# A change to a kernel

A Trainium2 kernel in Tile. Each change is traced through the code before it is run; then its result is given, and at the end why.

## The inputs

From the reference program:

~~~python
kernel_name = 'mk_gnn_resnorm_d1_gnn_r16_9d0d69'
_drawn_inputs = setup_inputs
def setup_inputs(seed: int=0):
    np.random.seed(seed)
    _w = jnp.asarray
    def _rec_inputs():
        import jax
        import jax.numpy as jnp
        _gk = jax.random.key(seed)
        x = -0.0003713 + 1 * jax.random.normal(jax.random.fold_in(_gk, 1), (6250, 256), jnp.float32)
        src = jax.random.randint(jax.random.fold_in(_gk, 2), (100000,), 0, 6250, jnp.int32)
        dst = jax.random.randint(jax.random.fold_in(_gk, 3), (100000,), 0, 6250, jnp.int32)
        _o = jnp.argsort(dst, stable=True)
        src = src[_o]
        dst = dst[_o]
        return (x, src, dst)
    x, src, dst = _rec_inputs()
    def _L0_gnn_setup():
        import jax, jax.numpy as jnp
        import numpy as np
        N_NODES = 3125
        def _gcn_layer(h_in, W, b, src, dst, norm_edge, n_nodes):
            h = h_in @ W
            msg = h[src] * norm_edge[:, None]
            agg = jax.ops.segment_sum(msg, dst, num_segments=n_nodes)
            return agg + b
        key = jax.random.key(seed)
        ks = jax.random.split(key, 8)
        n, c_in, c_out = (N_NODES, 256, 256)
        hid = 2 * c_out
        E = 50000
        x = jax.random.normal(ks[0], (n, c_in), dtype=jnp.float32)
        edge_index = jax.random.randint(ks[1], (2, E), 0, n, dtype=jnp.int64)
        def glorot(k, fan_in, fan_out):
            s = jnp.sqrt(6.0 / (fan_in + fan_out)).astype(jnp.float32)
            return jax.random.uniform(k, (fan_in, fan_out), jnp.float32, -s, s)
        return {'x': x, 'edge_index': edge_index, 'W1': glorot(ks[2], c_in, hid), 'b1': jnp.zeros((hid,), jnp.float32), 'W2': glorot(ks[3], hid, hid), 'b2': jnp.zeros((hid,), jnp.float32), 'W3': glorot(ks[4], hid, c_out), 'b3': jnp.zeros((c_out,), jnp.float32)}
    _L0_gnn_all = _L0_gnn_setup()
    _L0_gnn_in = {k: v for k, v in _L0_gnn_all.items() if k in ('W1', 'b1', 'W2', 'b2', 'W3', 'b3')}
    del _L0_gnn_all
    return {'x': x, 'src': src, 'dst': dst, 'L0_gnn_W1': _L0_gnn_in['W1'], 'L0_gnn_b1': _L0_gnn_in['b1'], 'L0_gnn_W2': _L0_gnn_in['W2'], 'L0_gnn_b2': _L0_gnn_in['b2'], 'L0_gnn_W3': _L0_gnn_in['W3'], 'L0_gnn_b3': _L0_gnn_in['b3']}
def setup_inputs(seed=0):
    import zlib
    import numpy as np
    out = dict(_drawn_inputs(seed))
    spreads = {'L0_gnn_b1': (0.0, 0.267), 'L0_gnn_b2': (0.0, 0.1), 'L0_gnn_b3': (0.0, 0.1)}
    factors = {'L0_gnn_W1': 8.0}
    for name, (base, spread) in spreads.items():
        noise = np.random.default_rng([zlib.crc32(name.encode()), seed]).standard_normal(out[name].shape)
        drawn = base * np.exp(spread * noise) if base else spread * noise
        out[name] = jnp.asarray(drawn.astype(out[name].dtype))
    for name, factor in factors.items():
        out[name] = (out[name] * factor).astype(out[name].dtype)
    return out
~~~

## The kernel

This version passes the check below. Parts that the changes do not touch are left out, as marked.

~~~python
from collections import deque
from contextlib import ExitStack
import concourse.bass as bass
import concourse.tile as tile
from concourse import mybir
from concourse.bass import ds
from concourse.masks import make_identity
from concourse._compat import with_exitstack
F32 = mybir.dt.float32
F32R = mybir.dt.float32r
BF16 = mybir.dt.bfloat16
I32 = mybir.dt.int32
U8 = mybir.dt.uint8
AF = mybir.ActivationFunctionType
ALU = mybir.AluOpType
DVE = mybir.EngineType.DVE
SP = mybir.EngineType.SP
POOL = mybir.EngineType.Pool
ACT = mybir.EngineType.Activation
P = 128
EPS = 1e-5
Q = 125
KF = 16
CAP = KF * P
GRP = 10
SOON = 2
LATE = 6
HOTS = 4
PIECE = 5
SPLIT_ROWS = (11, 7, 11)
LOANED = 4
RETURN = 6
SHORT = 5
COPIED = 3
ALONE_COPIED = 3
SPARE = 1
COUNTING = 3
FEW = 22
BOTH_FROM = 26
BOTH_LAG = 5
SPLIT = ((0, 0, BOTH_LAG), (1, 2, 8), (3, 4, 9))
EXTRA = 0
TEAM = 3
TEAMS = 4
HOME = 19
MANY = 29
ALONE = 2
G = 5
GB = Q // G
WIDE = 5
EVEN = Q // 16 * 16
def by_rows(queue, tile_rows, dram_rows, store=False):
    for s in (slice(0, EVEN), slice(EVEN, Q)):
        if store:
            queue.dma_start(out=dram_rows[s], in_=tile_rows[s])
        else:
            queue.dma_start(out=tile_rows[s], in_=dram_rows[s])
@with_exitstack
def general_path(ctx: ExitStack, tc: tile.TileContext, x, flat, wts, load_w3, room, out):
    nc = tc.nc
    w1_sb, w2_sb, w3_sb, b1, b2_sb, b3 = wts
    N, C = x.shape
    HID = w1_sb.shape[2]
    EC = flat.shape[1]
    E = flat.shape[0] * EC
    NB = (N + P - 1) // P
    NPAD = NB * P
    NBIN = NB + 1
    LAST = N - (NB - 1) * P
    NCH = (E + NB * (P - 1)) // P
    NST = NCH + 2
    KC = C // P
    KH = HID // P
    const = ctx.enter_context(tc.tile_pool(name="const", bufs=1))
    dram = ctx.enter_context(tc.tile_pool(name="dram", bufs=1, space=bass.MemoryType.DRAM))
    table0 = dram.tile([NPAD, C], F32, name="table0")
    table1 = dram.tile([NPAD, HID], F32, name="table1")
    table2 = dram.tile([NPAD, C], F32, name="table2")
    binned = dram.tile([P * NST, 1], I32, name="binned")
    b1_sb = const.tile([P, HID], F32, name="b1_sb")
    nc.scalar.dma_start(out=b1_sb, in_=bass.AP(tensor=b1.tensor, offset=b1.offset, ap=[[0, P], [1, HID]]))
    b3_sb = const.tile([P, C], F32, name="b3_sb")
    nc.scalar.dma_start(out=b3_sb, in_=bass.AP(tensor=b3.tensor, offset=b3.offset, ap=[[0, P], [1, C]]))
    agg = const.tile([P, NB, HID], F32, name="agg")
    dinv = const.tile([P, NB], F32, name="dinv")
    ident = const.tile([P, P], F32, name="ident")
    make_identity(nc, ident)
    cols_i = const.tile([P, P], I32, name="cols_i")
    nc.gpsimd.iota(cols_i, pattern=[[1, P]], base=0, channel_multiplier=0)
    cols = const.tile([P, P], F32, name="cols")
    nc.vector.tensor_copy(cols, cols_i)
    ones = const.tile([P, P], F32, name="ones")
    nc.vector.memset(ones, 1.0)
    sidx = const.tile([P, NST], I32, name="sidx")
    dlo = const.tile([P, NST], F32, name="dlo")
    blk_of = const.tile([1, NST], I32, name="blk_of")
    with tc.tile_pool(name="edges", bufs=1) as ep, \
            tc.tile_pool(name="scan", bufs=1) as sp, \
            tc.tile_pool(name="xin", bufs=4) as xp, \
            tc.tile_pool(name="ps_small", bufs=1, space=bass.MemoryType.PSUM) as pss:
        both = room[:, :2 * EC].bitcast(I32).rearrange("p (c t) -> p c t", t=2)
        nc.sync.dma_start(out=both, in_=flat)
        src_i = ep.tile([P, EC], I32, name="src_i", tag="e1")
        nc.vector.tensor_copy(src_i, both[:, :, 0])
        dst_i = ep.tile([P, EC], I32, name="dst_i", tag="e0")
        nc.vector.tensor_copy(dst_i, both[:, :, 1])
        pad = ep.tile([P, NST], I32, name="pad", tag="g0")
        nc.gpsimd.memset(pad, N * 256 + P)
        nc.sync.dma_start(out=binned.rearrange("(p g) o -> p (g o)", p=P), in_=pad)
        upper = ep.tile([P, P], F32, name="upper")
        part_i = ep.tile([P, 1], I32, name="part_i")
        nc.gpsimd.iota(part_i, pattern=[[0, 1]], base=0, channel_multiplier=1)
        part = ep.tile([P, 1], F32, name="part")
        nc.vector.tensor_copy(part, part_i)
        nc.vector.tensor_scalar(upper, cols, part, None, op0=ALU.is_gt)
        upper_eq = ep.tile([P, P], F32, name="upper_eq")
        nc.vector.tensor_scalar(upper_eq, cols, part, None, op0=ALU.is_ge)
        blk_i = ep.tile([P, EC], I32, name="blk_i", tag="e2")
# ... lines 119 to 125 left out
        cnt = ep.tile([P, NBIN], F32, name="cnt")
        for b in range(NBIN):
            eq = sp.tile([P, EC], BF16, name="eq")
            nc.vector.tensor_scalar(eq, blk, float(b), None, op0=ALU.is_equal, op1=ALU.add,
                                    accum_out=cnt[:, b:b + 1])
        tot_ps = pss.tile([P, NBIN], F32, name="tot_ps")
        nc.tensor.matmul(tot_ps, lhsT=ones, rhs=cnt, start=True, stop=True)
        tot_i = ep.tile([P, NBIN], I32, name="tot_i")
        nc.vector.tensor_scalar(tot_i, tot_ps, float(P - 1), None, op0=ALU.add)
        nch_i = ep.tile([P, NBIN], I32, name="nch_i")
        nc.vector.tensor_single_scalar(nch_i, tot_i, 7, op=ALU.logical_shift_right)
        nch = ep.tile([P, NBIN], F32, name="nch")
        nc.vector.tensor_copy(nch, nch_i)
        end = ep.tile([P, NBIN], F32, name="end")
        nc.vector.tensor_tensor_scan(end, ones[:, :NBIN], nch, 0.0, op0=ALU.mult, op1=ALU.add)
        first = ep.tile([P, NBIN], F32, name="first")
        nc.vector.tensor_sub(first, end, nch)
        before_ps = pss.tile([P, NBIN], F32, name="before_ps")
        nc.tensor.matmul(before_ps, lhsT=upper, rhs=cnt, start=True, stop=True)
        base = ep.tile([P, NBIN], F32, name="base")
        nc.vector.tensor_scalar(base, first, float(P), -1.0, op0=ALU.mult, op1=ALU.add)
        off = ep.tile([P, NBIN], F32, name="off")
# ... lines 148 to 150 left out
        for b in range(NBIN):
            mask = sp.tile([P, EC], I32, name="mask")
            nc.vector.tensor_scalar(mask, blk, float(b), None, op0=ALU.is_equal)
            rank = sp.tile([P, EC], F32, name="rank")
            nc.vector.tensor_tensor_scan(rank, ones[:, 0:1].to_broadcast([P, EC]), mask, off[:, b:b + 1], op0=ALU.mult, op1=ALU.add)
            nc.vector.copy_predicated(pos, mask, rank)
        pos_i = ep.tile([P, EC], I32, name="pos_i", tag="e0")
        nc.vector.tensor_copy(pos_i, pos)
        chunk_i = ep.tile([P, EC], I32, name="chunk_i", tag="e1")
        nc.vector.tensor_single_scalar(chunk_i, pos_i, 7, op=ALU.logical_shift_right)
        row_i = ep.tile([P, EC], I32, name="row_i", tag="e2")
# ... lines 162 to 170 left out
        totc_ps = pss.tile([NB, 1], F32, name="totc_ps")
        nc.tensor.matmul(totc_ps, lhsT=cnt[:, :NB], rhs=ones[:, 0:1], start=True, stop=True)
        totc_i = ep.tile([NB, 1], I32, name="totc_i")
        nc.vector.tensor_scalar(totc_i, totc_ps, float(P - 1), None, op0=ALU.add)
        nchc_i = ep.tile([NB, 1], I32, name="nchc_i")
        nc.vector.tensor_single_scalar(nchc_i, totc_i, 7, op=ALU.logical_shift_right)
        nchc = ep.tile([NB, 1], F32, name="nchc")
        nc.vector.tensor_copy(nchc, nchc_i)
        endc_ps = pss.tile([NB, 1], F32, name="endc_ps")
        nc.tensor.matmul(endc_ps, lhsT=upper_eq[:NB, :NB], rhs=nchc, start=True, stop=True)
        endc = ep.tile([NB, 1], F32, name="endc")
        nc.vector.tensor_copy(endc, endc_ps)
        chunk_no = ep.tile([NB, NST], I32, name="chunk_no", tag="g1")
        nc.gpsimd.iota(chunk_no, pattern=[[1, NST]], base=0, channel_multiplier=0)
        ended = ep.tile([NB, NST], F32, name="ended")
        nc.vector.tensor_scalar(ended, chunk_no, endc, None, op0=ALU.is_ge)
        for c0 in range(0, NST, 512):
            c1 = min(NST, c0 + 512)
            bo_ps = pss.tile([1, 512], F32, name="bo_ps")
            nc.tensor.matmul(bo_ps[:, :c1 - c0], lhsT=ones[:NB, 0:1], rhs=ended[:, c0:c1], start=True, stop=True)
            nc.vector.tensor_scalar(blk_of[:, c0:c1], bo_ps[:, :c1 - c0], float(NB - 1), None, op0=ALU.min)
        J = max(j for j in range(1, 25) if EC % j == 0)
        cols_b = ep.tile([P, P], BF16, name="cols_b")
        nc.vector.tensor_copy(cols_b, cols)
        lo_b = ep.tile([P, EC], BF16, name="lo_b")
        nc.vector.tensor_copy(lo_b, lo_i)
        blk_b = ep.tile([P, EC], BF16, name="blk_b")
        nc.vector.tensor_copy(blk_b, blk)
        deg_ps = pss.tile([P, NB], F32, name="deg_ps")
# ... lines 200 to 211 left out
        deg = ep.tile([P, NB], F32, name="deg")
        nc.vector.tensor_scalar(deg, deg_ps, 1.0, None, op0=ALU.add)
        root = ep.tile([P, NB], F32, name="root")
        nc.scalar.activation(root, deg, AF.Sqrt)
        nc.vector.reciprocal(dinv, root)
        real = ep.tile([P, 1], F32, name="real")
        nc.vector.tensor_scalar(real, part, float(LAST), None, op0=ALU.is_lt)
        nc.vector.tensor_mul(dinv[:, NB - 1:NB], dinv[:, NB - 1:NB], real)
        for b in range(NB):
            n = min(P, N - b * P)
            x_t = xp.tile([P, C], F32, name="x_t")
# ... lines 223 to 227 left out
        got = ep.tile([P, NST], I32, name="got", tag="g0")
        nc.sync.dma_start(out=got, in_=binned.rearrange("(p g) o -> p (g o)", p=P))
        nc.vector.tensor_single_scalar(sidx, got, 8, op=ALU.logical_shift_right)
        got_lo = ep.tile([P, NST], I32, name="got_lo", tag="g1")
# ... lines 232 to 234 left out
    onehot = ctx.enter_context(tc.tile_pool(name="onehot", bufs=6))
    work = ctx.enter_context(tc.tile_pool(name="work", bufs=2))
    small = ctx.enter_context(tc.tile_pool(name="small", bufs=4))
    ps_acc = ctx.enter_context(tc.tile_pool(name="ps_acc", bufs=4, space=bass.MemoryType.PSUM))
    ps_tr = ctx.enter_context(tc.tile_pool(name="ps_tr", bufs=2, space=bass.MemoryType.PSUM))
    ps_mm = ctx.enter_context(tc.tile_pool(name="ps_mm", bufs=2, space=bass.MemoryType.PSUM))
    AHEAD = 3
    def aggregate(table, width):
        accs = {}
        def sums(g):
            row = rows[g % len(rows)]
            nc.gpsimd.indirect_dma_start(
                out=row[:, :width], out_offset=None, in_=table,
                in_offset=bass.IndirectOffsetOnAxis(ap=sidx[:, g:g + 1], axis=0))
            hot = onehot.tile([P, P], F32, name="hot")
            nc.vector.tensor_scalar(hot, cols, dlo[:, g:g + 1], None, op0=ALU.is_equal)
            acc = ps_acc.tile([P, HID], F32, name="acc")
            nc.tensor.matmul(acc[:, :width], lhsT=hot, rhs=row[:, :width], start=True, stop=True)
            block = nc.values_load(blk_of[0:1, g:g + 1], engines=[DVE], min_val=0, max_val=NB - 1,
                                   skip_runtime_bounds_check_because="a count of ended bins, clamped to NB - 1")
            accs[g] = acc, block
# ... lines 256 to 263 left out
    def transposed(b, width):
        k_n = width // P
        z = work.tile([P, HID], F32, name="z")
        nc.scalar.activation(z[:, :width], agg[:, b, :width], AF.Copy, scale=dinv[:, b:b + 1])
        zt_ps = ps_tr.tile([P, KH, P], F32, name="zt_ps")
        for k in range(k_n):
            nc.tensor.transpose(zt_ps[:, k, :], z[:, k * P:(k + 1) * P], ident)
        zt = work.tile([P, KH, P], F32, name="zt")
        nc.vector.tensor_copy(zt[:, :k_n], zt_ps[:, :k_n])
        return zt
    aggregate(table0, C)
    for b in range(NB):
        zt = transposed(b, C)
        y_ps = ps_mm.tile([P, HID], F32, name="mm")
        for k in range(KC):
            nc.tensor.matmul(y_ps, lhsT=zt[:, k, :], rhs=w1_sb[:, k, :], start=(k == 0), stop=(k == KC - 1))
        y = work.tile([P, HID], F32, name="y")
# ... lines 281 to 285 left out
    for b in range(NB):
        zt = transposed(b, HID)
        ht_ps = ps_mm.tile([P, KH, P], F32, name="mm")
# ... lines 289 to 292 left out
        ht = work.tile([P, KH, P], F32, name="ht")
        for f in range(KH):
            nc.scalar.activation(ht[:, f, :], ht_ps[:, f, :], AF.Relu, bias=b2_sb[:, f:f + 1])
        u_ps = ps_mm.tile([P, HID], F32, name="mm")
# ... lines 297 to 301 left out
    eps = const.tile([P, 1], F32, name="eps")
    nc.vector.memset(eps, EPS)
    for b in range(NB):
        n = min(P, N - b * P)
        xr = work.tile([P, C], F32, name="xr")
        nc.sync.dma_start(out=xr[:n], in_=x[b * P:b * P + n, :])
        y = work.tile([P, HID], F32, name="y")
        nc.vector.scalar_tensor_tensor(y[:n, :C], agg[:n, b, :C], dinv[:n, b:b + 1], b3_sb[:n],
                                       op0=ALU.mult, op1=ALU.add)
        r = work.tile([P, C], F32, name="r")
        nc.vector.scalar_tensor_tensor(r[:n], y[:n, :C], 0.0, xr[:n], op0=ALU.max, op1=ALU.add)
        stats = small.tile([P, nc.vector.BN_STATS_DIM], F32, name="stats")
        nc.vector.bn_stats(stats[:n], r[:n])
        mv = small.tile([P, nc.vector.BN_AGGR_DIM], F32, name="mv")
        nc.vector.bn_aggr(mv[:n], stats[:n])
        sd = small.tile([P, 1], F32, name="sd")
        nc.scalar.activation(sd[:n], mv[:n, 1:2], AF.Sqrt, bias=eps[:n])
        rs = small.tile([P, 1], F32, name="rs")
        nc.vector.reciprocal(rs[:n], sd[:n])
        o = work.tile([P, C], F32, name="o")
        nc.vector.tensor_scalar(o[:n], r[:n], mv[:n, 0:1], rs[:n], op0=ALU.subtract, op1=ALU.mult)
        nc.scalar.dma_start(out=out[b * P:b * P + n, :], in_=o[:n])
def rows_of(room, g):
    at = g // 10 * 2560 % room.shape[1]
    return room[:Q, at:at + 2560].rearrange("p (b c) -> p b c", b=10)
@with_exitstack
def sorted_path(ctx: ExitStack, tc: tile.TileContext, x, edges, starts, found, wts, biases, room, late, out):
# ... lines 329 to 333 left out
    N, C = x.shape
    HID = w1_sb.shape[2]
    EC = d.shape[1]
    NB = N // Q
    KC = C // P
    KH = HID // P
    NG = NB // GRP
    CUTS = NB // PIECE
    const = ctx.enter_context(tc.tile_pool(name="sconst", bufs=1))
    dram = ctx.enter_context(tc.tile_pool(name="sdram", bufs=1, space=bass.MemoryType.DRAM))
    tables = [dram.tile([N + 1, w], F32, name=f"tab{i}") for i, w in enumerate((C, HID, C))]
    both_halves = dram.tile([N + 1, 2 * C], F32, name="both")
    kept = dram.tile([MANY, Q, NB * Q], U8, name="kept")
    all_parts = const.tile([P, NB, 2 * C], F32R, name="parts")
    parts = all_parts[:Q]
    src = const.tile([P, NB, KF], I32, name="ssrc")
    dlo = const.tile([P, NB, KF + 1], F32, name="sdlo")
    rest = const.tile([P, NG, 2], I32, name="rest")
    dinv = const.tile([Q, NB], F32, name="sdinv")
    NW = -(-MANY * GB // Q)
    slots = const.tile([P, NW, 2, Q], BF16, name="slots")
    ps_mat = ctx.enter_context(tc.tile_pool(name="sps_mat", bufs=1, space=bass.MemoryType.PSUM))
    mat_bank = ps_mat.tile([P, HID], F32, name="mat_ps")
    win_bank = ps_mat.tile([P, HID], F32, name="win_ps")
    ident_r = const.tile([P, P], F32R, name="ident_r")
    ident = ident_r.bitcast(F32)
    cols = const.tile([P, P], F32, name="scols")
    loops = const.tile([P, P], U8, name="loops")
    own0 = const.tile([Q, 1], F32, name="own0")
    scratch = w2_sb.rearrange("p k n -> p (k n)")
    held, idle = {}, {}
    def free(name, bank=None):
        held[name] -= 1
        if name in idle:
            idle[name].append(bank)
    def take(name, most):
        while held.get(name, 0) >= most:
            yield 1
        held[name] = held.get(name, 0) + 1
    common = deque([win_bank])
    early_copy = [None]
    def one_of_common(left):
        while len(common) <= left:
            yield 1
        return common.popleft()
    seen = 0
    def all_windows():
        nonlocal seen
        for t in range(NW):
            yield from windows(t)
            seen += 1
# ... lines 385 to 443 left out
    with tc.tile_pool(name="sdeg1", bufs=1) as dp1, tc.tile_pool(name="sdeg", bufs=2) as dp, \
            tc.tile_pool(name="ps_deg", bufs=2, space=bass.MemoryType.PSUM) as psd:
        ed = dp1.tile([P, NB, KF, 2], I32, name="ed")
        last_x = dp1.tile([P, GRP * C], F32, name="last_x")[:Q].rearrange("p (b c) -> p b c", b=GRP)
        def load_edges(eng, queue, blocks):
            for b in blocks:
                at = nc.values_load(starts[0:1, b:b + 1], engines=[eng], min_val=0, max_val=edges.shape[0] - CAP,
                                    skip_runtime_bounds_check_because="a count of edges, behind which CAP more places are filled")
                with nc.allow_non_contiguous_dma(reason="a run of edges over the partitions"):
                    queue.dma_start(out=ed[:, b], in_=edges[ds(at, CAP), :].rearrange("(p j) t -> p j t", p=P))
        def x_of(g):
            return last_x if g == NB - GRP else rows_of(room, g)
        VS = Q + 1
        same = dp1.tile([P, P], F32, name="same")
        keys_i = dp1.tile([P, G * NB], I32, name="keys_i")
        base_i = dp1.tile([P, NB], I32, name="base_i")
        low_i = dp1.tile([P, 2], I32, name="slow_i")
        low = dp1.tile([P, 2], F32, name="slow")
        ones_b = dp1.tile([P, 1], BF16, name="ones_b")
        step = dp1.tile([P, Q], F32, name="step")
        eps = const.tile([P, 1], F32, name="seps")
        zero = dp1.tile([1, HID], F32, name="szero")
        keys = const.tile([P, G * NB], BF16, name="keys")
        own_i = dp1.tile([Q, 1], I32, name="sown_i")
        member = dp1.tile([P, NB], BF16, name="member")
        hot_rest = dp1.tile([P, NG, Q], BF16, name="hot_rest")
        def numbers():
            nc.gpsimd.iota(low_i, pattern=[[-P, 2]], base=0, channel_multiplier=1)
            nc.gpsimd.iota(base_i, pattern=[[Q, NB]], base=0, channel_multiplier=0)
            nc.gpsimd.iota(keys_i, pattern=[[1, G * NB]], base=0, channel_multiplier=0)
            make_identity(nc, same)
            nc.gpsimd.iota(own_i, pattern=[[0, 1]], base=0, channel_multiplier=G)
            nc.gpsimd.memset(ones_b, 1.0)
            nc.gpsimd.memset(eps, EPS)
            nc.gpsimd.memset(zero, 0.0)
            nc.vector.tensor_copy(low, low_i)
        def beyond():
            behind = dp1.tile([P, NB], F32, name="behind")
            nc.vector.tensor_sub(behind, ends, more)
            here = dp1.tile([P, NB], F32, name="here")
# ... lines 484 to 487 left out
            place = dp1.tile([P, NG], F32, name="place")
            nc.vector.reduce_sum(place, behind.rearrange("p (g b) -> p g b", b=GRP), axis=mybir.AxisListType.X)
            place_i = dp1.tile([P, NG], I32, name="place_i")
# ... lines 491 to 495 left out
        def rest_counted():
            of = dlo[:, :, KF]
            nc.vector.tensor_tensor(of.rearrange("p (g b) -> p g b", b=GRP), rest[:, :, 1:2].to_broadcast([P, NG, GRP]),
                                    base_i.rearrange("p (g b) -> p g b", b=GRP), op=ALU.subtract)
            nc.vector.tensor_single_scalar(member, of, 0.0, op=ALU.is_ge)
            nc.vector.scalar_tensor_tensor(member, of, float(Q), member, op0=ALU.is_lt, op1=ALU.mult)
            node = dp1.tile([P, NB], F32, name="node")
            nc.vector.tensor_mul(node, of, member)
            nodes = dp1.tile([P, NG], F32, name="nodes")
            nc.vector.reduce_sum(nodes, node.rearrange("p (g b) -> p g b", b=GRP), axis=mybir.AxisListType.X)
            nc.vector.tensor_tensor(hot_rest, cols[:, :Q].unsqueeze(1).to_broadcast([P, NG, Q]),
                                    nodes.unsqueeze(2).to_broadcast([P, NG, Q]), op=ALU.is_equal)
        def counted(g):
# ... lines 509 to 511 left out
            near = dp.tile([P, 2, GRP, KF], BF16, name="near")
# ... lines 513 to 515 left out
            full = dp.tile([P, GRP, VS], BF16, name="sfull")
            nc.vector.tensor_tensor(full, every, dlo[:, gs, KF - 1:KF].to_broadcast([P, GRP, VS]), op=ALU.is_gt)
            begun = dp.tile([P, GRP, VS], BF16, name="begun")
            nc.vector.tensor_tensor(begun, every, dlo[:, gs, 0:1].to_broadcast([P, GRP, VS]), op=ALU.is_gt)
            part_ps = psd.tile([VS, GRP, KF], F32, name="part_ps")
            full_ps = psd.tile([VS, GRP], F32, name="full_ps")
# ... lines 522 to 528 left out
            below = dp.tile([VS, GRP, KF], F32, name="sbelow")
            nc.vector.tensor_scalar(below, part_ps, low[:VS, 1:2], None, op0=ALU.is_lt)
            n_part = dp.tile([VS, GRP], F32, name="n_part")
            nc.vector.reduce_sum(n_part, below, axis=mybir.AxisListType.X)
            n_below = dp.tile([VS, GRP], F32, name="n_below")
            nc.vector.scalar_tensor_tensor(n_below, full_ps, float(KF), n_part, op0=ALU.mult, op1=ALU.add)
            deg_ps = psd.tile([Q, GRP], F32, name="sdeg_ps")
            nc.tensor.matmul(deg_ps, lhsT=step[:VS, :], rhs=n_below, start=True, stop=False)
            nc.tensor.matmul(deg_ps, lhsT=hot_rest[:, g // GRP, :], rhs=member[:, gs], start=False, stop=True)
            root = dp.tile([Q, GRP], F32, name="sroot")
# ... lines 539 to 551 left out
        def in_parts(g):
            gs = slice(g, g + GRP)
            nc.scalar.copy(parts[:, gs, :C], x_of(g))
            nc.vector.tensor_sub(parts[:, gs, C:], x_of(g), parts[:, gs, :C].bitcast(F32))
# ... lines 556 to 575 left out
            def search():
                nonlocal idle_slots
                if idle_slots > 0:
                    idle_slots -= 1
                else:
                    idle_slots = next(searches) // 2
# ... lines 582 to 596 left out
    MW = -(-NB * Q // 4 // 8) * 8
    places = made, *used = [room[:Q, n * MW:(n + 1) * MW].bitcast(U8)[:, :NB * Q].rearrange("p (k v) -> p k v", v=Q)
                            for n in range(3)]
    HW = -(-WIDE * (Q + G * NB) // 2 // 4) * 4
# ... lines 601 to 612 left out
    onehot = ctx.enter_context(tc.tile_pool(name="sonehot", bufs=3))
    work = ctx.enter_context(tc.tile_pool(name="swork", bufs=2))
    small = ctx.enter_context(tc.tile_pool(name="ssmall", bufs=4))
# ... lines 616 to 618 left out
    pieces = one.enter_context(tc.tile_pool(name="spieces", bufs=5))
    def split_rows_of(stack, name, i, width):
        pool = stack.enter_context(tc.tile_pool(name=name, bufs=1))
        return deque(pool.tile([P, 2 * width], F32R, name=f"halves{n}") for n in range(SPLIT_ROWS[i]))
    split = split_rows_of(one, "sfirst_split", 0, C)
    nc.sync.dma_start(out=b1_sb, in_=bass.AP(tensor=b1.tensor, offset=b1.offset, ap=[[0, P], [1, HID]]))
    ps_cols = ctx.enter_context(tc.tile_pool(name="sps_cols", bufs=1, space=bass.MemoryType.PSUM))
    near = ps_cols.tile([P, 512], F32, name="near_cols")
    near_cols = near[:, :G * NB]
    nc.vector.tensor_copy(near_cols, keys)
    ps_sum = ctx.enter_context(tc.tile_pool(name="sps_sum", bufs=1, space=bass.MemoryType.PSUM))
    accs = [ps_sum.tile([P, HID], F32, name=f"sacc{n}") for n in range(3)]
    mm_bank = ps_sum.tile([P, HID], F32, name="smm")
    tr_bank = ps_sum.tile([P, HID], F32, name="str")
    common += accs + [mm_bank, tr_bank, mat_bank]
    def counts(blocks, places, rush=0, at_once=False):
        def bank_for_pair():
            if at_once:
                return common.popleft() if len(common) > SPARE and len(full) < COUNTING else None
            if held.get("tr", 0) == 0:
                held["tr"] = 1
                return tr_bank
        def bank_back(bank):
            if at_once:
                common.append(bank)
            else:
                cooling.append(ticks + SOON)
        def compared(out, numbers):
            shape = list(out.shape)
            nc.vector.tensor_tensor(out, near_cols[:, :shape[2]].unsqueeze(1).to_broadcast(shape),
                                    numbers.unsqueeze(2).to_broadcast(shape), op=ALU.is_equal)
        hot = {}
# ... lines 651 to 653 left out
        def oldest_copied():
            if full:
                copied(full[0][0])
                return True
# ... lines 658 to 729 left out
    def carved(words):
        nonlocal cut
        cut += words
        assert cut <= tail.shape[1]
        return tail[:, cut - words:cut]
    RING = 3
# ... lines 736 to 750 left out
        def fetch_counts(g, c):
            for n, b in enumerate(groups[g]):
                by_rows(nc.sync, team_used[c // 2 % 2][n].rearrange("p k v -> p (k v)"), kept[b][:, c * PIECE * Q:(c + 2) * PIECE * Q])
        def next_counts(g, c):
            if c + 2 < CUTS:
                fetch_counts(g, c + 2)
            elif g + 1 < len(groups):
                fetch_counts(g + 1, c + 2 - CUTS)
        def load(p):
            if 2 * p < len(units):
                k = units[2 * p][1]
                by_rows(nc.sync, streamed[p % RING], tables[1][k * Q:(k + 2) * Q, :].rearrange("(b p) c -> p b c", p=Q))
        def piece(g, c, n):
            nc.scalar.copy(team_pieces[(g * CUTS + c) % 2][n], team_used[c // 2 % 2][n][:, c % 2 * PIECE:(c % 2 + 1) * PIECE, :])
            if c % 2 and n == TEAM - 1:
                next_counts(g, c - 1 + 2)
        def half(u, h):
            if u < len(units):
                to, row = both_parts[u % 3], streamed[u // 2 % RING][:, u % 2, :]
                if h == 0:
                    nc.scalar.copy(to[:, :HID], row)
                else:
                    nc.vector.tensor_sub(to[:, HID:], row, to[:, :HID].bitcast(F32))
# ... lines 774 to 845 left out
        def converted(c):
            split.rotate(-1)
            piece = split[-1][:Q, :PIECE * Q].rearrange("p (k v) -> p k v", v=Q)
            nc.scalar.copy(piece, made[:, c * PIECE:(c + 1) * PIECE, :])
            return piece
# ... lines 851 to 860 left out
    def fetch_first():
        by_rows(nc.sync, made.rearrange("p k v -> p (k v)"), kept[many[0]])
        yield 1
    def fetch(b, chunk):
        by_rows(nc.sync, used[len(there) % 2].rearrange("p k v -> p (k v)"), kept[b])
        there.append(chunk)
    team_ended = [None]
    def layer(i, width, gathered, dense, after, rows, first=0, spacing=1.0, extras=(), filler=None):
# ... lines 869 to 872 left out
        idle.update(acc=accs[:2] if i == 1 else list(accs), acc_d=[mm_bank, win_bank, mat_bank])
# ... lines 874 to 888 left out
        def go_fixed(chunk):
            for item in list(fixed):
                if item[0] <= chunk:
                    wait = next(item[1], None)
                    if wait is None:
                        fixed.remove(item)
                    else:
                        item[0] = chunk + wait
        def go(chunk):
            for item in list(going):
                if item[0] <= chunk + late:
                    wait = next(item[1], None)
                    if wait is None:
                        going.remove(item)
                    else:
                        item[0] = chunk + late + min(wait, item[2])
        def need(chunk, name, most):
            nonlocal late
            while held.get(name, 0) >= most:
                late += 1
                go(chunk)
            held[name] = held.get(name, 0) + 1
        def sum_bank(name, most):
            nonlocal late
            if i == 0:
                while not common:
                    if early_copy[0]():
                        break
                    late += 1
                    go(chunk)
                return common.popleft()
            need(now, name, most)
            return idle[name].pop(0)
        def ended(chunk, b, acc, bank="acc"):
            most = LATE if chunk < total - 2 * KF else 1
            going.append([chunk + late + min((3, SOON, LATE)[i], most), after(b, acc, bank), most])
            for item in going:
                item[2] = most
        team_ended[0] = lambda b, acc, bank: ended(now, b, acc, bank)
        hots = []
        def more_hots():
            c0 = len(hots) * HOTS
            n = min(HOTS, len(gathered) * (KF + 1) - c0)
            if n > 0:
                at = gathered[0] * (KF + 1) + c0
                hot = onehot.tile([P, HOTS, Q], F32R, name="shot")
                nc.vector.tensor_tensor(hot[:, :n], near_cols[:, :Q].unsqueeze(1).to_broadcast([P, n, Q]),
                                        dlo.rearrange("p b j -> p (b j)")[:, at:at + n].unsqueeze(2).to_broadcast([P, n, Q]),
                                        op=ALU.is_equal)
                hots.append(hot)
        def converted(m, c):
            piece = pieces.tile([Q, PIECE, Q], F32R, name="piece")
            convert = nc.vector.tensor_copy if i == 2 and c % 4 == 1 else nc.scalar.copy
            made_or_read = places[m % len(places)] if i == 0 else used[m % 2] if m else made
            convert(piece, made_or_read[:, c * PIECE:(c + 1) * PIECE, :])
            return piece
# ... lines 945 to 947 left out
        def of_both(c):
            n, b, _ = items[c]
            return i == 0 and (n * GRP if b is None else b) >= BOTH_FROM
        def halved(c):
            return 0 <= c < total and items[c][1] is not None and i > 0
        acc = None
        of_ten, to_split = {}, {}
        ten_halves = split.popleft() if i == 1 else None
        shared, rows = rows[:2], rows[2:]
        def gather(c):
            nonlocal turn
            n, b, j = items[c]
            table = both_halves if of_both(c) else tables[i]
            if (i, b, j) == (0, BOTH_FROM, BOTH_LAG + 1):
                hot_stores.appendleft(late_hot_room)
            if b is None:
                row, at = split.popleft() if of_both(c) else shared[n % 2], rest[:, n, 0:1]
                of_ten[n] = row
                if i == 1:
                    to_split[c + SPLIT[i][2] + 1] = n
            elif of_both(c):
                row, at = split.popleft(), src[:, b, j:j + 1]
                split_rows[c] = row
            else:
                row, at = rows[turn % len(rows)], src[:, b, j:j + 1]
                (landed if i > 0 else split_rows)[c] = row
                turn += 1
            nc.gpsimd.indirect_dma_start(out=row, out_offset=None, in_=table,
                                         in_offset=bass.IndirectOffsetOnAxis(ap=at, axis=0))
        def product(c):
            nonlocal acc
            n, b, j = items[c]
            if b is None:
                return
            if j == 0:
                acc = sum_bank("acc", 2 if i == 1 else 3)
                if i != 1:
                    nc.tensor.matmul(acc[:Q], lhsT=ident_r[:Q, :Q], rhs=parts[:, b], start=True, stop=False)
            if i == 1 and j == KF - LATE:
                by_rows(nc.sync, own_row, tables[1][b * Q:(b + 1) * Q, :])
            several = [(j, split_rows.pop(c))]
            if j == KF - 1:
                several.append((KF, of_ten[b // GRP]))
            for k, row in several:
                at = n * (KF + 1) + k
                if at % HOTS == 0:
                    more_hots()
                hot = hots[at // HOTS][:, at % HOTS]
                if row.dtype != F32R:
                    hot = hot.bitcast(F32)
                size = min(row.shape[1], HID)
                for c0 in range(0, row.shape[1], size):
                    nc.tensor.matmul(acc[:Q, :size], lhsT=hot, rhs=row[:, c0:c0 + size], start=(i == 1 and k == c0 == 0),
                                     stop=(k == KF and c0 + size == row.shape[1]))
            halves = several[0][1]
            if i == 1 and halves in loaned:
                on_loan.remove(halves)
            if halves.dtype == F32R and (returning is None or halves not in loaned):
                split.append(halves)
            if j == KF - 1:
                if i == 1:
                    nc.scalar.activation(own_row, own_row, AF.Copy, scale=dinv[:, b:b + 1])
                ended(now, b, acc)
        ahead = 4 if i == 2 else 2
        bank = "acc_d" if i == 2 else "acc"
        with tc.manual_schedule():
            more_hots()
            to_sum = 0
            for chunk in range(total + (SHORT if i == 1 else lag)):
# ... lines 1017 to 1045 left out
                while done < until:
                    m, k = divmod(done, NB)
                    if k == 0:
                        if chunk < total - 1 and (len(there) <= m or there[m] > chunk):
                            break
                        assert len(there) > m
# ... lines 1052 to 1054 left out
                    if k % PIECE == 0:
                        while len(got) < min(len(dense) * CUTS, done // PIECE + 1 + ahead):
                            n, c = divmod(len(got), CUTS)
                            if n > m and (len(there) <= n or there[n] > chunk):
                                break
                            got.append(converted(n, c))
                    nc.tensor.matmul(acc_d[:Q], lhsT=got[done // PIECE][:, k % PIECE, :], rhs=parts[:, k],
                                     start=(k == 0), stop=(k == NB - 1))
                    done += 1
                    if k == NB - 1:
                        finished += 1
                        ended(chunk, dense[m], acc_d, bank)
            assert not [item for item in fixed if item[1] is not team_work]
            while going:
                late += 1
                go(chunk)
                if i == 0:
                    next(team_work)
                if filler is not None:
                    next(filler, None)
            while filler is not None and begun % PIECE:
                next(filler)
    def transposed(z, width, got, bank):
        zt_ps = bank[:, :KH * Q].rearrange("p (k v) -> p k v", v=Q)
        for k in range(width // P):
            nc.tensor.transpose(zt_ps[:, k, :], z[:, k * P:(k + 1) * P], ident[:Q, :Q])
        free("zs")
        got.append(zt_ps)
    def after1(b, acc, bank):
        got = []
        yield from take("zs", 2)
        zs = work.tile([Q, HID], F32, name="szs")
        nc.scalar.activation(zs[:, :C], acc[:Q, C:], AF.Copy, scale=dinv[:, b:b + 1])
        yield 1
        nc.vector.scalar_tensor_tensor(zs[:, :C], acc[:Q, :C], dinv[:, b:b + 1], zs[:, :C], op0=ALU.mult, op1=ALU.add)
        common.append(acc)
        yield SOON + 2
        turns = yield from one_of_common(0)
        transposed(zs, C, got, turns)
        yield SOON + 2
        yield from take("zt", 2)
# ... lines 1096 to 1107 left out
        y = work.tile([Q, HID], F32, name="st")
        nc.vector.tensor_add(y, y_ps, b1_sb[:Q])
        common.append(bank)
        yield 1
        nc.scalar.activation(y, y, AF.Relu, scale=dinv[:, b:b + 1])
        by_rows(nc.sync, y, tables[1][b * Q:(b + 1) * Q, :], store=True)
    def after2(b, acc, bank):
        got = []
        soon = SOON + 2
        if bank == "acc":
            yield from take("zs", 2)
            zs = work.tile([Q, HID], F32, name="szs")
            nc.vector.scalar_tensor_tensor(zs, acc[:Q], dinv[:, b:b + 1], own_row, op0=ALU.mult, op1=ALU.add)
            yield SOON
            transposed(zs, HID, got, acc)
            yield soon
        else:
            yield from take(f"sum{b % TEAM}", 1)
            zs = team_sums[b % TEAM]
            nc.vector.tensor_scalar(zs, acc[:Q], dinv[:, b:b + 1], None, op0=ALU.mult)
            free(bank, acc)
            yield SOON
            while now < steps(TEAM * TEAMS) - 2 * KF and (len(couple) != 1 or held.get("turn", 0)):
                yield 1
        yield from take("turn", 1)
# ... lines 1133 to 1139 left out
        else:
            yield from take("win", 1)
            zt_ps = win_bank[:, :KH * Q].rearrange("p (k v) -> p k v", v=Q)
            for k in range(KH):
                nc.tensor.transpose(zt_ps[:, k, :], zs[:, k * P:(k + 1) * P], ident[:Q, :Q])
            free(f"sum{b % TEAM}")
            yield SOON
# ... lines 1147 to 1158 left out
        for f2 in range(0, KH, each):
# ... lines 1160 to 1170 left out
            for _ in range(2):
                if now < steps(TEAM * TEAMS) - 4 * KF and held.get("acc", 0) < 2 and not any(held.get(f"sum{t}", 0) for t in range(TEAM)):
                    yield 1
            for f in range(each):
# ... lines 1175 to 1189 left out
        u = work.tile([Q, HID], F32, name="st").rearrange("p (h c) -> p h c", h=2)
# ... lines 1191 to 1194 left out
        for to, h in runs:
            n = to.stop - to.start
            nc.vector.tensor_tensor(u[:, h], u_ps[:, h], dinv[:, to].unsqueeze(2).to_broadcast([Q, n, C]), op=ALU.mult)
        free("win")
        for to, h in runs:
            by_rows(nc.sync, u[:, h], tables[2][to.start * Q:to.stop * Q, :].rearrange("(h p) c -> p h c", p=Q), store=True)
            if not teams_done and to.stop > HOME:
                waiting.extend(range(to.start, to.stop))
            else:
                nc.scalar.copy(parts[:, to, :C], u[:, h])
        here = [(to, h) for to, h in runs if to.start not in waiting]
        yield SOON
        for to, h in here:
            nc.vector.tensor_sub(parts[:, to, C:], u[:, h], parts[:, to, :C].bitcast(F32))
    def after3(b, acc, bank):
        yield from take("y", 2)
# ... lines 1211 to 1213 left out
        y = work.tile([Q, HID], F32, name="szs")[:, :C]
        nc.vector.scalar_tensor_tensor(y, acc[:Q, :C], dinv[:, b:b + 1], b3_sb[:Q], op0=ALU.mult, op1=ALU.add)
        nc.vector.scalar_tensor_tensor(y, acc[:Q, C:], dinv[:, b:b + 1], y, op0=ALU.mult, op1=ALU.add)
        free(bank, acc)
        yield LATE
        r_o = work.tile([Q, HID], F32, name="st")
# ... lines 1220 to 1222 left out
        stats = small.tile([Q, nc.vector.BN_STATS_DIM], F32, name="sstats")
        nc.vector.bn_stats(stats, r)
        mv = small.tile([Q, nc.vector.BN_AGGR_DIM], F32, name="smv")
        nc.vector.bn_aggr(mv, stats)
        sd = small.tile([Q, 1], F32, name="ssd")
        nc.scalar.activation(sd, mv[:, 1:2], AF.Sqrt, bias=eps[:Q])
        yield SOON
        rs = small.tile([Q, 1], F32, name="srs")
        nc.vector.reciprocal(rs, sd)
        nc.vector.tensor_scalar(o, r, mv[:, 0:1], rs, op0=ALU.subtract, op1=ALU.mult)
        free("y")
        by_rows(nc.scalar, o, out[b * Q:(b + 1) * Q, :], store=True)
    now = 0
    few, many, every = list(range(FEW)), list(range(MANY)), list(range(NB))
    def both_stored(first):
        for b in (*range(first, NB, GRP // 2), *range(0, first, GRP // 2)):
            to = slice(b, b + GRP // 2)
            by_rows(nc.sync, parts[:, to].bitcast(F32),
                    both_halves[b * Q:(b + GRP // 2) * Q, :].rearrange("(b p) c -> p b c", p=Q), store=True)
            yield 5
    def steps(b):
        return (NB - b) * KF + NG - b // GRP
    def other_parts():
        for g in (0, GRP):
            for h in range(0, GRP, PIECE):
                gs = slice(g + h, g + h + PIECE)
                held_x = x_of(g)[:, h:h + PIECE]
                nc.scalar.copy(parts[:, gs, :C], held_x)
                yield 1
                nc.vector.tensor_sub(parts[:, gs, C:], held_x, parts[:, gs, :C].bitcast(F32))
                yield 1
    team_work = teams([every[g * TEAM:(g + 1) * TEAM] for g in range(TEAMS)])
    first = 16
    spacing = 15.0
    layer(0, C, every[FEW:], few, after1, first_rows, first, spacing, [(0, other_parts()), (2, both_stored(2 * GRP)), (0, searches), (1, counts(many[:FEW + EXTRA], places, GB, True)), (0, team_work)])
    assert len(common) == 7 - len(team_banks)
    def last_weights():
        load_w2()
        load_w3()
        yield 1
    one.close()
    two = early.enter_context(ExitStack())
    pairs = two.enter_context(tc.tile_pool(name="slate_pairs", bufs=1))
    hot_stores = deque(pairs.tile([P, WIDE * (Q + G * NB)], BF16, name=f"hot_pair{n}") for n in range(2))
    split = split_rows_of(two, "swide_split", 1, HID)
    split += loaned
    own_row = two.enter_context(tc.tile_pool(name="sown_row", bufs=1)).tile([P, HID], F32, name="own_row")[:Q]
    gap = (steps(TEAM * TEAMS) - 60) // (MANY - FEW - EXTRA)
    layer(1, HID, every[TEAM * TEAMS:], [], after2, wide_rows,
          extras=[(5, last_weights()), (0, team_work), (20, home())]
          + [(10 + gap * n, counts([b], (made,))) for n, b in enumerate(many[FEW + EXTRA:])]
          + [(steps(TEAM * TEAMS) - 2 * KF, fetch_first())], filler=ahead_of_time())
    assert begun % PIECE == 0
# ... lines 1276 to 1278 left out
    b3_sb = ctx.enter_context(tc.tile_pool(name="slate_bias", bufs=1)).tile([P, C], F32, name="sb3")
    nc.sync.dma_start(out=b3_sb, in_=bass.AP(tensor=b3.tensor, offset=b3.offset, ap=[[0, P], [1, C]]))
    pieces = ctx.enter_context(tc.tile_pool(name="slate_pieces", bufs=6))
# ... lines 1282 to 1285 left out
def kernel_body(ctx: ExitStack, tc: tile.TileContext, x, edges, dst, w1, b1, w2, b2, w3, b3, out):
    nc = tc.nc
    N, C = x.shape
    HID = w1.shape[1]
    NB = N // Q
    NT = NB + 1
    EC = (edges.shape[0] - CAP) // P
    KC = C // P
    KH = HID // P
    flat = edges[:P * EC, :].rearrange("(p c) t -> p c t", p=P)
    wpool = ctx.enter_context(tc.tile_pool(name="weights", bufs=1))
    w13 = wpool.tile([P, KC * HID], F32, name="w13")
    w1_sb = w13.rearrange("p (k n) -> p k n", n=HID)
    w3_sb = w13.rearrange("p (k n) -> p k n", n=C)
    w2_sb = wpool.tile([P, KH, HID], F32, name="w2_sb")
    b2_sb = wpool.tile([P, KH], F32, name="b2_sb")
    room = wpool.tile([P, 40 * C], F32, name="room")
    d = wpool.tile([P, EC], F32, name="d")
    nxt = wpool.tile([P, 1], F32, name="nxt")
    ones = wpool.tile([P, 1], F32, name="fones")
    starts = wpool.tile([1, NT], I32, name="starts")
    other = wpool.tile([1, 1], I32, name="other")
    line = wpool.tile([P, NT], F32, name="line")
    more = wpool.tile([P, NB], F32, name="more")
    ends = wpool.tile([P, NB], F32, name="ends")
    with tc.tile_pool(name="find", bufs=1) as fp, \
            tc.tile_pool(name="ps_find", bufs=1, space=bass.MemoryType.PSUM) as psf:
        d_i = fp.tile([P, EC], I32, name="d_i")
        next_i = fp.tile([P, 1], I32, name="next_i")
        far_i = fp.tile([P, EC], I32, name="far_i")
        def load_x(queue, to, g):
            by_rows(queue, to, x[g * Q:(g + GRP) * Q, :].rearrange("(b p) c -> p b c", p=Q))
        def late_w():
            with nc.allow_non_contiguous_dma(reason="one bias per partition"):
                nc.sync.dma_start(out=b2_sb, in_=b2.rearrange("(k p) -> p k", p=P))
            nc.sync.dma_start(out=w1_sb, in_=w1.rearrange("(k p) n -> p k n", p=P))
        def load_w2():
            nc.sync.dma_start(out=w2_sb, in_=w2.rearrange("(k p) n -> p k n", p=P))
        def load_w3():
            nc.sync.dma_start(out=w3_sb, in_=w3.rearrange("(k p) n -> p k n", p=P))
        thr_i = fp.tile([P, NT], I32, name="thr_i")
        thr = fp.tile([P, NT], F32, name="thr")
        own_i = fp.tile([NT, 1], I32, name="own_i")
        own = fp.tile([NT, 1], F32, name="own_thr")
        ident = fp.tile([P, P], F32, name="fident")
        within = fp.tile([P, NB], F32, name="within")
        warm = fp.tile([1, 1], F32, name="warm")
        with tc.manual_schedule():
# ... lines 1334 to 1351 left out
            full = fp.tile([P, NT], F32, name="full")
            nc.vector.tensor_scalar(full, thr, nxt, None, op0=ALU.is_gt)
            sel = fp.tile([P, NT], F32, name="sel")
            nc.vector.scalar_tensor_tensor(sel, thr, d[:, 0:1], full, op0=ALU.is_gt, op1=ALU.subtract)
            half = (EC + 1) // 2
            row_ps = [psf.tile([NT, half], F32, name=f"row_ps{h}") for h in range(2)]
            tot_ps = psf.tile([NT, 2], F32, name="ftot_ps")
# ... lines 1359 to 1363 left out
            falls = fp.tile([P, 2, EC], F32, name="falls")
# ... lines 1365 to 1367 left out
            parts = fp.tile([NT, 2], F32, name="parts")
            for h in range(2):
                c0, c1 = h * half, min(EC, (h + 1) * half)
                below = fp.tile([NT, half], F32, name=f"below{h}")
                nc.vector.tensor_scalar(below[:, :c1 - c0], row_ps[h][:, :c1 - c0], own, None, op0=ALU.is_lt, op1=ALU.add,
                                        accum_out=parts[:, h:h + 1])
            tot = fp.tile([NT, 2], F32, name="ftot")
            nc.vector.tensor_copy(tot, tot_ps)
            in_row = fp.tile([NT, 1], F32, name="in_row")
            nc.vector.scalar_tensor_tensor(in_row, parts[:, 0:1], parts[:, 1:2], tot[:, 1:2], op0=ALU.add, op1=ALU.mult)
            at = fp.tile([NT, P], F32, name="at")
            nc.vector.scalar_tensor_tensor(at, tot[:, 0:1].to_broadcast([NT, P]), float(EC),
                                           in_row.to_broadcast([NT, P]), op0=ALU.mult, op1=ALU.add)
            line_ps = psf.tile([P, NT], F32, name="line_ps")
            nc.tensor.matmul(line_ps, lhsT=at, rhs=ident[:NT, :NT], start=True, stop=True)
            bad = fp.tile([P, 1], F32, name="bad")
            nc.vector.reduce_sum(bad, falls, axis=mybir.AxisListType.XY)
            bad_ps = psf.tile([1, 1], F32, name="bad_ps")
# ... lines 1386 to 1388 left out
            length = fp.tile([P, NB], F32, name="length")
# ... lines 1390 to 1392 left out
            over = fp.tile([1, NB], F32, name="over")
            n_over = fp.tile([1, 1], F32, name="n_over")
# ... lines 1395 to 1405 left out
_INS = ["x", "edges", "dst", "L0_gnn_W1", "L0_gnn_b1", "L0_gnn_W2", "L0_gnn_b2", "L0_gnn_W3", "L0_gnn_b3"]
def kernel(**inputs):
# ... lines 1408 to 1424 left out
    for name in _INS:
        a = arrays[name]
        feeds[f"in_{name}"] = a
        args.append(nc.dram_tensor(f"in_{name}", a.shape, mybir.dt.from_np(a.dtype), kind="ExternalInput").ap())
    args.append(nc.dram_tensor("out_0", inputs["x"].shape, F32, kind="ExternalOutput").ap())
# ... lines 1430 to 1434 left out
~~~

## The check

Each version is built for the chip and then run in the instruction-level simulator with its race detector on. The run must end, and the outputs must be finite and agree with the reference within bounds. A version can fail by a data race, a semaphore race, a deadlock, NaN or inf, wrong values, a read of memory that it has not written, or a refusal by the build. The simulator fills memory that was never written with NaN and refuses most reads of bytes that still belong to an earlier tile. Tile gives a tile its slot at its first write; tiles of one tag take their slots in the order in which the code first writes them, while other ready work may be reordered; a deadlock over slots is found when the kernel is built.

## Change 1, to the kernel above

~~~diff
--- before.py
+++ after.py
@@ -36,7 +36,7 @@
 SPARE = 1
 COUNTING = 3
 FEW = 22
-BOTH_FROM = 26
+BOTH_FROM = 24
 BOTH_LAG = 5
 SPLIT = ((0, 0, BOTH_LAG), (1, 2, 8), (3, 4, 9))
 EXTRA = 0
@@ -950,7 +950,7 @@
             return i == 0 and (n * GRP if b is None else b) >= BOTH_FROM
         def halved(c):
             return 0 <= c < total and items[c][1] is not None and i > 0
-        acc = None
+        acc = own_product = None
         of_ten, to_split = {}, {}
         ten_halves = split.popleft() if i == 1 else None
         shared, rows = rows[:2], rows[2:]
@@ -975,13 +975,14 @@
             nc.gpsimd.indirect_dma_start(out=row, out_offset=None, in_=table,
                                          in_offset=bass.IndirectOffsetOnAxis(ap=at, axis=0))
         def product(c):
-            nonlocal acc
+            nonlocal acc, own_product
             n, b, j = items[c]
             if b is None:
                 return
             if j == 0:
                 acc = sum_bank("acc", 2 if i == 1 else 3)
-                if i != 1:
+                own_product = i == 2 or i == 0 and b < BOTH_FROM
+                if own_product:
                     nc.tensor.matmul(acc[:Q], lhsT=ident_r[:Q, :Q], rhs=parts[:, b], start=True, stop=False)
             if i == 1 and j == KF - LATE:
                 by_rows(nc.sync, own_row, tables[1][b * Q:(b + 1) * Q, :])
@@ -997,7 +998,7 @@
                     hot = hot.bitcast(F32)
                 size = min(row.shape[1], HID)
                 for c0 in range(0, row.shape[1], size):
-                    nc.tensor.matmul(acc[:Q, :size], lhsT=hot, rhs=row[:, c0:c0 + size], start=(i == 1 and k == c0 == 0),
+                    nc.tensor.matmul(acc[:Q, :size], lhsT=hot, rhs=row[:, c0:c0 + size], start=(not own_product and k == c0 == 0),
                                      stop=(k == KF and c0 + size == row.shape[1]))
             halves = several[0][1]
             if i == 1 and halves in loaned:
@@ -1084,9 +1085,15 @@
         got = []
         yield from take("zs", 2)
         zs = work.tile([Q, HID], F32, name="szs")
-        nc.scalar.activation(zs[:, :C], acc[:Q, C:], AF.Copy, scale=dinv[:, b:b + 1])
-        yield 1
-        nc.vector.scalar_tensor_tensor(zs[:, :C], acc[:Q, :C], dinv[:, b:b + 1], zs[:, :C], op0=ALU.mult, op1=ALU.add)
+        if b < BOTH_FROM:
+            nc.scalar.activation(zs[:, :C], acc[:Q, C:], AF.Copy, scale=dinv[:, b:b + 1])
+            yield 1
+            nc.vector.scalar_tensor_tensor(zs[:, :C], acc[:Q, :C], dinv[:, b:b + 1], zs[:, :C], op0=ALU.mult, op1=ALU.add)
+        else:
+            nc.vector.tensor_tensor(zs, acc[:Q], parts[:, b].bitcast(F32), op=ALU.add)
+            nc.scalar.activation(zs[:, C:], zs[:, C:], AF.Copy, scale=dinv[:, b:b + 1])
+            yield 1
+            nc.vector.scalar_tensor_tensor(zs[:, :C], zs[:, :C], dinv[:, b:b + 1], zs[:, C:], op0=ALU.mult, op1=ALU.add)
         common.append(acc)
         yield SOON + 2
         turns = yield from one_of_common(0)
@@ -1239,7 +1246,7 @@
             to = slice(b, b + GRP // 2)
             by_rows(nc.sync, parts[:, to].bitcast(F32),
                     both_halves[b * Q:(b + GRP // 2) * Q, :].rearrange("(b p) c -> p b c", p=Q), store=True)
-            yield 5
+            yield 2
     def steps(b):
         return (NB - b) * KF + NG - b // GRP
     def other_parts():
~~~

### Trace

1. The hunks, in order.
 - `BOTH_FROM` goes from 26 to 24. It steers `of_both`, the `late_hot_room` hand-over and, newly, `product` and `after1`.
 - `own_product` is a new closure variable of `layer`, declared `nonlocal` in `product`.
 - The identity matmul of `parts[:, b]` into `acc` is dropped in layer 0 for b >= 24.
 - The `start` flag of the gathered matmuls becomes `not own_product and k == c0 == 0`.
 - `after1` gets a second branch for b >= 24: a vector add of `acc[:Q]` and `parts[:, b]` into all of `zs`, a scalar scale in place on the upper half, and a vector combine.
 - `both_stored` yields 2 instead of 5.

2. Item numbering in layer 0. `every[FEW:]` is blocks 22 to 49, and `steps(22)` is 28*16 + 5 - 2 = 451, so 448 edge steps and 3 "ten" items (groups 2, 3, 4). The ten of group 2 comes first, so block 22 starts at item 1, block 24 at 33 and block 26 at 65. The first read of `both_halves` thus moves from about chunk 65 to about chunk 33. The exact call of `gather` lies in left-out lines.

3. Is `both_halves` fully stored, in traced order, before item 33 reads it? `both_stored(20)` starts at chunk 2 and takes b = 20, 25, ..., 45, 0, 5, 10, 15: ten stores. With `item[0] = chunk + wait` and a wait of 2, they fall at chunks 2, 4, ..., 20. The old spacing put the last at 47, which would have been too late for 33. The new last store at 20 precedes 33 by 13 chunks, against 18 before. The gather is traced after the stores and gets a dependency on them, so slow DMA only delays it. The shorter yield closes this.

4. Are the stored `parts` written by then? `other_parts` starts at chunk 0: blocks 0-4 copied at 0 and subtracted at 1, 5-9 at 2 and 3, 10-14 at 4 and 5, 15-19 at 6 and 7. Their stores are at 14, 16, 18 and 20. Blocks 20 to 49 are stored at 2 to 12 (formerly 2 to 27). Their writer is `in_parts`. For group 40 it reads `last_x`, which lives in the `sdeg1` pool that ends before the layer, so that group is written earlier. `other_parts` names only groups 0 and 10, which leaves 20 and 30 to `in_parts` too. The call lines are left out, but the old store of group 20 at chunk 2 already relied on them.

5. Ten rows. `n * GRP >= BOTH_FROM` is false for 20 and true for 30 and 40, under 24 as under 26. Blocks 24 to 29 therefore take ten row 2 from `shared[0]`, an F32 row 256 wide holding whole values. It is added with `acc[:Q, :256]` at k = 16 with `hot.bitcast(F32)`. This is correct in value, since the other half of those columns needs no low part for them.

6. The `start` flag, by hand. For block 24, j = 0: `own_product` is False, and the row is from `split`, 2*C = 512 wide. `size = min(512, 512)`, so there is one matmul with c0 = 0 and `start` True over all 512 columns and Q output rows. j = 1 to 15 accumulate; k = 16 has `stop` True. The page on PSUM in the Trainium skill says that a first matmul with its clearing flag overwrites and later ones add where the bit is set, and all 512 columns were written at k = 0. No stale bank content remains.

7. The other cases. Block 23: `own_product` True, the identity matmul has `start` True over 512 columns, the gathered ones none; the upper half is the own low part, as before. Layer 1: False, so `start` at k = c0 = 0 as before; the second half c0 = 512 accumulates. Layer 2: True, as before. Could a later block's flag leak into an earlier one's matmuls? `product` takes items in order and sets the flag at j = 0, so all 16 steps of a block use their own value.

8. The self term is now added in `after1`. Dense blocks in layer 0 are `few`, 0 to 21, so they take the old branch and do not receive it twice. For b >= 24, zs = [hi sum + x hi, lo sum + x lo], then `zs[:, C:]` is scaled by `dinv` and the combine gives dinv*hi + dinv*lo. The old value was dinv*(hi + lo) with the same terms, so it agrees.

9. Does `parts[:, b]` still hold layer 0's halves when the late `after1` reads it? The printed overwrites of `parts` are in `after2`, which belongs to layer 1. Layer 0 ends with `while going:`, which runs all `after1` generators out. `team_work` advances there too; its blocks are `every[0:12]`, and where its buffers lie is in left-out lines. `teams` is partly left out; in the printed lines the read comes first.

10. Legality of the new operands. `tensor_tensor` has one PSUM input of 125 x 512 F32 and one SBUF input, both from partition 0. The page on PSUM allows a VectorE instruction at most one tensor input from PSUM, which holds. `parts[:, b].bitcast(F32)` is [125, 512], matching `zs`. The scalar op and the combine are exact in-place overlaps. Tile orders the vector, scalar, vector chain on `zs`.

11. Tag `szs`: `take("zs", 2)` precedes the tile and `free("zs")` follows the transposes, so two slots suffice. All of `zs` is written before it is read. `acc` is read only by the add, before `common.append(acc)`; the next matmul into it waits for that read.

12. `split` rows. 11 rows; the tens of groups 3 and 4 keep one each, leaving 9. With `SPLIT[0][2]` = 5, about 6 are out at a time, and `split.append(halves)` returns each F32R row. Blocks 24 and 25 add only duration.

13. `late_hot_room` now joins `hot_stores` at block 24, j = 6. With lag 5 the products have then reached block 24, so the F32 rows of block 23 are already traced as read, the same relation as at 26. Its definition and the use in `counts` are left out; the effect is an earlier extra store for pairs, with accesses still tracked.

14. Weighing. The riskiest access is the gather from `both_halves` at item 33, closed by `yield 2`, with the last store at chunk 20. Next is the bank without its identity matmul, closed by the 512-wide `start` at k = 0. The residue is the left-out `counts` and `teams` timing. The forecast is a pass.

Verdict before the run: it passes the check (chance of passing: 84 in 100).

### Result

The version passed the check. It also gave the right result on a Trainium2 chip.

## Why change 1 passed

A near version read memory that it had not written, or went out of bounds:

~~~text
RuntimeError: Attempt to read data for psum tensor smm_889 (id: 27) accessed memory that's partially uninitialized
~~~

From that version to this one:

~~~diff
--- before.py
+++ after.py
@@ -951,5 +951,5 @@
         def halved(c):
             return 0 <= c < total and items[c][1] is not None and i > 0
-        acc = None
+        acc = own_product = None
         of_ten, to_split = {}, {}
         ten_halves = split.popleft() if i == 1 else None
@@ -976,5 +976,5 @@
                                          in_offset=bass.IndirectOffsetOnAxis(ap=at, axis=0))
         def product(c):
-            nonlocal acc
+            nonlocal acc, own_product
             n, b, j = items[c]
             if b is None:
@@ -982,5 +982,6 @@
             if j == 0:
                 acc = sum_bank("acc", 2 if i == 1 else 3)
-                if i == 2:
+                own_product = i == 2 or i == 0 and b < BOTH_FROM
+                if own_product:
                     nc.tensor.matmul(acc[:Q], lhsT=ident_r[:Q, :Q], rhs=parts[:, b], start=True, stop=False)
             if i == 1 and j == KF - LATE:
@@ -998,5 +999,5 @@
                 size = min(row.shape[1], HID)
                 for c0 in range(0, row.shape[1], size):
-                    nc.tensor.matmul(acc[:Q, :size], lhsT=hot, rhs=row[:, c0:c0 + size], start=(i < 2 and k == c0 == 0),
+                    nc.tensor.matmul(acc[:Q, :size], lhsT=hot, rhs=row[:, c0:c0 + size], start=(not own_product and k == c0 == 0),
                                      stop=(k == KF and c0 + size == row.shape[1]))
             halves = several[0][1]
@@ -1085,5 +1086,5 @@
         yield from take("zs", 2)
         zs = work.tile([Q, HID], F32, name="szs")
-        if b < FEW:
+        if b < BOTH_FROM:
             nc.scalar.activation(zs[:, :C], acc[:Q, C:], AF.Copy, scale=dinv[:, b:b + 1])
             yield 1
~~~

The weakest place is layer 0's blocks 22 and 23. They are summed from edges, but `of_both` is false for them, so each gathered row comes from `tables[0]`, C = 256 wide. With `size = min(row.shape[1], HID)` the gathered matmuls write only `acc[:Q, :256]`. Columns 256 to 511 get data solely from the identity matmul of the 512-wide `parts[:, b]`, which `own_product = i == 2 or i == 0 and b < BOTH_FROM` keeps for them. `if b < BOTH_FROM` in `after1` then picks the branch that expects the own term in the bank. From block 24 on, split rows are 512 wide, so the first gathered matmul with `start` covers the whole bank.

The near version dropped the identity matmul for all of layer 0 (`if i == 2`) and branched on `b < FEW`, that is 22. Blocks 22 and 23 then read all of `acc[:Q]` in `tensor_tensor` with the upper half unwritten. The message fits: `smm` is `mm_bank`, a member of `common`, "partially uninitialized". It names no instruction, but the diff from the near version changes what runs for layer 0's blocks 22 and 23 only, and no other edge-summed layer 0 block has narrow rows at k = 0.

The deciding rule, that unwritten PSUM may as a rule not be read, comes from the check and the message. The near version on a chip: not run.

The trace in hindsight. The outcome was right, and steps 6 and 7 decided it: block 24 opens with one 512-wide `start` matmul, while block 23 keeps the identity product. That closes exactly what the near version broke, although step 14 ranked it second, behind the `both_halves` gather. The recounts hold: 451 items, last store at chunk 20 (formerly 47), margins 13 and 18. The item order in step 2, the `in_parts` calls in step 4, the kind of the shared rows in step 5, the lag in steps 12 and 13 and `late_hot_room` rest on left-out lines. The pass settles those doubts for the simulator run, and the right result on the chip agrees.

To carry over. When a term that opened a PSUM accumulation moves to a later vector add, check for each block that the remaining matmuls write every column the add reads, and that both places use the same block threshold.
